# A change to a kernel

A Trainium2 kernel in raw Bass. Each change is traced through the code before it is run; then its result is given, and at the end why.

## The inputs

From the reference program:

~~~python
kernel_name = 'mk_adaln_ffn_d1_seqx_r4_d07a2f'
~~~

The reference program's inputs, by name, type and shape:

~~~text
x: float32 [64, 64, 1024]
cond_512: float32 [64, 128]
L0_cond_weights: float32 [4, 64, 64, 3]
L0_cond_biases: float32 [4, 64]
L0_cond_mod_w: float32 [4, 64, 128]
L0_cond_mod_b: float32 [4, 64]
L0_ffn_W_up: float32 [1024, 1024]
L0_ffn_gate_w: float32 [4, 1024]
L0_ffn_expert_bias: float32 [4]
L0_ffn_lora_A: float32 [4, 8, 1024]
L0_ffn_lora_B: float32 [4, 1024, 8]
~~~

## The kernel

This version passes the check below. Parts that the changes do not touch are left out, as marked.

~~~python
from contextlib import ExitStack
import concourse.bass as bass
from concourse import mybir
F32 = mybir.dt.float32
F32R = mybir.dt.float32r
ALU = mybir.AluOpType
ACT = mybir.ActivationFunctionType
AX_X = mybir.AxisListType.X
P = 128
HI, LO = 0, 1
def adaln_ffn_kernel(
    nc: bass.Bass,
    x: bass.AP,
    cond: bass.AP,
    conv_w: bass.AP,
    conv_b: bass.AP,
    mod_w: bass.AP,
    mod_b: bass.AP,
    W_up: bass.AP,
    gate_w: bass.AP,
    expert_bias: bass.AP,
    lora_A: bass.AP,
    lora_B: bass.AP,
    out: bass.AP,
):
    B, C, T = x.shape
    L, _, _, K = conv_w.shape
    D = cond.shape[1]
    E = gate_w.shape[0]
    R = lora_A.shape[1]
    ER = E * R
    PAIRS = B // 2
    S = T // 2
    SB = S // P
    CH = 2 * SB
    GA = E + ER
    NW = GA + T
    SCALE = float(1.0 / (C * K) ** 0.5)
    EPS = 1e-8
    BLUR = [0.125, 0.375, 0.375, 0.125]
    M = 6
    HB = T // P
    REG = [(0, GA + 2 * P), (GA + 2 * P, 3 * P), (GA + 5 * P, 3 * P)]
    assert C == 64 and P == 2 * C and T == 1024 and D == P and L == 4 and K == 3 and NW == 1060
    EDGES = 2
    ctx = ExitStack()
    with ctx:
        def sb(name, shape, dt=F32):
            return ctx.enter_context(nc.sbuf_tensor(name, shape, dt))
        def pb(name):
            return ctx.enter_context(nc.psum_tensor(name, [P, 512], F32))
        def sem(name):
            return ctx.enter_context(nc.semaphore(name))
# ... lines 54 to 63 left out
        b0d = sb("b0d", [P, B])
# ... lines 65 to 72 left out
        wT = sb("wT", [P, L * K, P])
        V1T = sb("V1T", [P, M, C])
        V3T = sb("V3T", [P, M, C])
# ... lines 76 to 84 left out
        WT = sb("WT", [P, 2, CH, NW], F32R)
        with ExitStack() as early:
            w_nat = early.enter_context(nc.sbuf_tensor("w_nat", [P, L, C * K], F32))
            modw_nat = early.enter_context(nc.sbuf_tensor("modw_nat", [P, 2, D], F32))
            modwT = early.enter_context(nc.sbuf_tensor("modwT", [D, L, 2, C], F32))
            s_sq = early.enter_context(nc.sbuf_tensor("s_sq", [P, L, B], F32))
        BT = sb("BT", [3 * ER, T], F32R)
        lb3 = sb("lb3", [P, HB, 3, ER], F32R)
        first_w = sb("first_w", [P, E])
        X = sb("X", [P, 2, T + 2])
        XS = sb("XS", [P, 2, 2, 3, S // 2], F32R)
        H = sb("H", [P, 2, 2 * (S + 4)])
        G = sb("G", [P, 2, 2, 3, S // 2 + 2], F32R)
        TT = sb("TT", [P, 2, 2, 4 * C], F32R)
        Q = sb("Q", [P, 2, 5 * C], F32R)
        R32 = sb("R32", [P, 12 * C])
        with ExitStack() as early:
            w2_sum = early.enter_context(nc.sbuf_tensor("w2_sum", [P, L, C], F32))
            w2_sumT = early.enter_context(nc.sbuf_tensor("w2_sumT", [C, L, P], F32))
            w_dup = early.enter_context(nc.sbuf_tensor("w_dup", [P, L * K, 2, C], F32))
            cond_nat = early.enter_context(nc.sbuf_tensor("cond_nat", [C, D], F32))
            w_blur = early.enter_context(nc.sbuf_tensor("w_blur", [C, 2, K, C], F32))
            small = early.enter_context(nc.sbuf_tensor("small", [2 * L, P], F32))
        RR = sb("RR", [P, 2, 2, 12 * C], F32R)
        mid = sb("mid", [P, S])
        with ExitStack() as edge:
            def tmp(name, shape, dt=F32):
                return edge.enter_context(nc.sbuf_tensor(name, shape, dt))
# ... lines 113 to 120 left out
        Y = sb("Y", [P, 2, S])
        YT = sb("YT", [P, 2, 2, CH, P], F32R)
        rows = sb("rows", [P, 3, T])
        OUT, XR = rows[:, 0:2, :], rows[:, 2, :]
# ... lines 125 to 132 left out
        hrB = ctx.enter_context(nc.psum_tensor("hrB", [P, 2, 512], F32))
        hB, rB = hrB[:, 0, :], hrB[:, 1, :]
        qB, yB, tB = pb("qB"), pb("yB"), pb("tB")
# ... lines 136 to 145 left out
        dve_setup = sem("dve_setup")
# ... lines 147 to 155 left out
        wT_ready = sem("wT_ready")
# ... lines 157 to 162 left out
        scales_ready = sem("scales_ready")
# ... lines 164 to 171 left out
        he_psum = sem("he_psum")
        he_ready = sem("he_ready")
        h_col_ready = sem("h_col_ready")
        ue_psum = sem("ue_psum")
        ue_ready = sem("ue_ready")
# ... lines 177 to 180 left out
        etab_ready = sem("etab_ready")
# ... lines 182 to 188 left out
        x_diff, h_psum, h_mid = sem("x_diff"), sem("h_psum"), sem("h_mid")
# ... lines 190 to 205 left out
        GA_BANK = 6
        LATE = 6
        LATE_PLACE = (2, 1, 2, 1, 2, 2)
        NB = 2 * HB - LATE + 3
        def half_of(n):
            return n if n < GA_BANK else n - 3
        def banks_to(block):
            return 2 * block + 2 + (0 if 2 * block < GA_BANK else 3)
        def pe_waits_for_bank(pe, n):
            if n - 3 in (GA_BANK + 1, GA_BANK + 2):
                pe.wait_ge(wt_hi, n - 2)
            elif n >= 3:
                pe.wait_ge(wt_lo, n - 2 - (0 if n - 3 <= GA_BANK else 2))
        def upto(i, a):
            return i * 2 + (a + 1)
        def w_up_place(part, h):
            c0, o0 = CH // 2 * (h % 2), GA + P * (h // 2)
            return WT[:, part, c0:c0 + CH // 2, o0:o0 + P]
        def col(tab, i, a):
            return tab[:, bass.ds(i * 2 + a, 1)]
# ... lines 226 to 239 left out
            def load_x(i):
                sp.dma_start(X[0:C, :, 2:T + 2], x_conv[i]).then_inc(x_landed, 16)
                sp.dma_start(X[C:P, :, 1:T + 1], x_conv[i]).then_inc(x_landed, 16)
# ... lines 243 to 259 left out
            def step(i, par, load=True, xr=True, store=True):
                if load:
                    sp.wait_ge(xs_lo, upto(i + 1, 1))
                    load_x(i + 2)
                if store:
                    sp.wait_ge(added, i * 3)
                    sp.dma_start(out_rows[i - 1], OUT[:, 1 - par, :]).then_inc(out_stored[1 - par], 16)
                if xr:
                    sp.dma_start(XR, x_rows[i]).then_inc(xr_landed, 16)
# ... lines 269 to 280 left out
        def _(pool):
# ... lines 282 to 304 left out
            def x_differences(i):
                pool.wait_ge(x_landed, i * 32 + 32)
                for d in range(2):
                    ins = nc.gpsimd.tensor_tensor(X[:, :, 2 * d + 1:T:4], X[:, :, 4 * d:4 * d + T - 3:4], X[:, :, 2:T:4],
                                                  ALU.subtract)
                ins.then_inc(x_diff, 1)
            def h_columns(i, a):
                pool.wait_ge(h_out, upto(i, a))
                nc.gpsimd.tensor_copy(H[:, a, 2:2 * S + 3:2 * S].unsqueeze(2),
                                      h_col[:, :, bass.ds(i * 2 + a, 1)]).then_inc(h_cols, 1)
            def y_columns(i, a):
                pool.wait_ge(y_out, upto(i, a))
                nc.gpsimd.tensor_copy(Y[:, a, 0:S:S - 1].unsqueeze(2),
                                      y_fix[:, 0:2, bass.ds(i * 2 + a, 1)]).then_inc(y_cols, 1)
            def step(i, ahead=True):
                for a in range(2):
                    h_columns(i, a)
                if ahead:
                    x_differences(i + 1)
                for a in range(2):
                    y_columns(i, a)
# ... lines 326 to 340 left out
            for n in range(2):
                ins = nc.gpsimd.tensor_scalar(w_blur[:, n, :, :], w_dup[0:C, K:2 * K, 0, :], 2 * BLUR[n], None, ALU.mult)
            ins.then_inc(v1n_ready, 1)
            pool.wait_ge(v1n_ready, 1)
            for j in range(4):
# ... lines 346 to 366 left out
        def _(act):
# ... lines 368 to 371 left out
            for i in range(L):
                ins = nc.scalar.activation(w_dup[:, K * i:K * i + K, :, :],
                                           wv[:, i, :, :].unsqueeze(2).broadcast_to([P, K, 2, C]), ACT.Copy)
            ins.then_inc(w_dup_ready, 1)
            act.wait_ge(w_dup_ready, 1)
            def taps(n):
                act.wait_ge(wT_psum, n + 1)
                if n == 0:
                    act.wait_ge(w2_ready, 1)
                nc.scalar.activation(wT[:, 4 * n:4 * n + 4, :], fB[n][:, :].rearrange("p (t o) -> p t o", o=P),
                                     ACT.Copy).then_inc(wT_ready, 1)
            T0, T2 = 0, 2 * K
            act.wait_ge(pool_zero, 2)
# ... lines 385 to 387 left out
            act.wait_ge(w2T_psum, 1)
            nc.scalar.activation(w2_sumT[:], hB[0:C, :].rearrange("p (i o) -> p i o", o=P), ACT.Copy).then_inc(w2T_ready, 1)
            taps(1)
            act.wait_ge(wT_ready, 1)
            for r0, c0, tab, tap in ((0, 0, 0, 0), (C, 0, 0, 1), (C, C, 0, 0), (0, 0, 1, 2), (0, C, 1, 1), (C, C, 1, 2)):
                ins = nc.scalar.activation(stat32[r0:r0 + C, tab, c0:c0 + C], wT[r0:r0 + C, T0 + tap, c0:c0 + C], ACT.Copy)
            ins.then_inc(l0_tables, 1)
            act.wait_ge(var_ready, 1)
            nc.scalar.activation(rt_tmp[:], var[:], ACT.Sqrt).then_inc(root_ready, 1)
            taps(2)
            act.wait_ge(v1_ready, 1)
            for e in range(2):
                r = slice(C * e, C * e + C)
                ins = nc.scalar.activation(stat32[r, 4:7, :].rearrange("p t (a c) -> p t a c", a=2),
                                           V1T[r, e::2, :].unsqueeze(2).broadcast_to([C, 3, 2, C]), ACT.Copy)
            ins.then_inc(act_tables, 1)
            def t_tables():
                act.wait_ge(v3_ready, 1)
                for w in range(3):
                    nc.scalar.activation(t_const[0:C, w, :], V3T[0:C, 5 - 2 * w, :], ACT.Copy)
                    ins = nc.scalar.activation(t_const[C:P, w + 1, :], V3T[C:P, 4 - 2 * w, :], ACT.Copy)
                ins.then_inc(act_tables, 1)
                act.wait_ge(act_tables, 2)
            def edge_tables():
                act.wait_ge(pool_zero, 3)
                for r0, c0, tab, tap in ((0, 0, 0, 1), (0, C, 0, 0), (C, 0, 0, 2), (C, C, 0, 1), (C, 0, 1, 0), (0, C, 2, 2)):
                    nc.scalar.activation(v_tab[r0:r0 + C, tab, c0:c0 + C], wT[r0:r0 + C, T2 + tap, c0:c0 + C], ACT.Copy)
                for e in range(2):
                    r = slice(C * e, C * e + C)
                    nc.scalar.activation(y_tab[r, 0:3, 0:C], V3T[r, e::2, :], ACT.Copy)
                    tail = nc.scalar.activation(y_tab[r, 1:4, C:P], V3T[r, e::2, :], ACT.Copy)
                tail.then_inc(etab_ready, 1)
            def split_x(i, a, first=False):
                act.wait_ge(x_diff, i + 1)
                if not first:
                    act.wait_ge(h_psum, i)
                nc.scalar.activation(XS[:, a, HI, :, :], X[:, a, 1:T + 1].rearrange("p (m g) -> p g m", g=4)[:, 0:3, :],
                                     ACT.Copy, scale=col(s0, i, a)).then_inc(xs_hi, 1)
            def scale_t(i, a, first=False):
                if not first:
                    act.wait_ge(q_psum, upto(i, a) - 2)
                nc.scalar.activation(TT[:, a, HI, :], t_const[:], ACT.Copy, scale=col(E3, i, a)).then_inc(t_hi, 1)
            def h_from_psum(i):
                act.wait_ge(h_psum, i + 1)
                nc.scalar.activation(mid[:], yB[:], ACT.Copy).then_inc(h_mid, 1)
            def q_split(i, a):
                act.wait_ge(q_psum, upto(i, a))
                if not isinstance(i, int) or i or a:
                    act.wait_ge(r_psum, upto(i, a) - 1)
                nc.scalar.activation(Q[:, HI, :], qB[:, 0:5 * C], ACT.Copy, scale=col(E2, i, a)).then_inc(q_hi, 1)
            def h_split(i, a, first=False):
                act.wait_ge(h_diff, upto(i, a))
                if not first:
                    act.wait_ge(y_psum, upto(i, a) - 2)
                nc.scalar.activation(G[:, a, HI, :, 0:S // 2 + 1],
                                     H[:, a, 1:2 * S + 5].rearrange("p (m g) -> p g m", g=4)[:, 0:3, :],
                                     ACT.Copy).then_inc(h_hi, 1)
            def r_from_psum(i, a):
                act.wait_ge(r_psum, upto(i, a))
                if not isinstance(i, int) or i or a:
                    act.wait_ge(r_lo, upto(i, a) - 1)
                if not isinstance(i, int) or i or a:
                    act.wait_ge(r_lo, upto(i, a) - 1)
                nc.scalar.activation(R32[0:C, 0:7 * C], rB[0:C, 0:7 * C], ACT.Copy,
                                     scale=E1[0:C, bass.ds(i * 2 + a, 1)]).then_inc(r_lower, 1)
            def r_split(i, a, first=False):
                act.wait_ge(r_sum, upto(i, a))
                if not first:
                    act.wait_ge(y_psum, upto(i, a) - 2)
                nc.scalar.activation(RR[:, a, HI, :], R32[:], ACT.Copy).then_inc(r_hi, 1)
            def y_from_psum(i, a):
                act.wait_ge(y_psum, upto(i, a))
                if a:
                    act.wait_ge(y_out, upto(i, 0))
                nc.scalar.activation(mid[:, 0:S // 2], hB[:, 0:S // 2], ACT.Identity,
                                     scale=d_all[:, 3, bass.ds(i * 2 + a, 1)],
                                     bias=y_fix[:, 2, bass.ds(i * 2 + a, 1)]).then_inc(y_x2, 1)
            def yt_out(i, a, par, wait=True):
                act.wait_ge(yt_psum, upto(i, a))
                if wait:
                    act.wait_ge(f_psum, i * 3 - 3)
                nc.scalar.activation(YT[:, par, HI, :, C * a:C * a + C],
                                     tB[:, :].rearrange("p (c o) -> p c o", o=C), ACT.Copy).then_inc(yt_hi, 1)
            def step(i, par, conv=True, ffn=True, ahead=True, late=False):
                if conv:
                    q_split(i, 0)
                if ffn:
                    yt_out(i - 1, 1, 1 - par, wait=not (isinstance(i, int) and i <= 2))
                if conv:
                    h_from_psum(i)
                    if late:
                        late_bank(0)
                        late_bank(1)
                    h_split(i, 0)
                    if late:
                        late_bank(2)
                        late_bank(3)
                    r_from_psum(i, 0)
                    q_split(i, 1)
                    if late:
                        late_bank(4)
                    r_split(i, 0)
                    h_split(i, 1)
                    if ahead:
                        scale_t(i + 1, 0)
                    r_from_psum(i, 1)
                    r_split(i, 1)
                    if late:
                        late_bank(5)
                    y_from_psum(i, 0)
                if ffn:
                    act.wait_ge(zt_psum, i)
                    nc.scalar.activation(zT[:], tB[0:3 * ER, 0:P], ACT.Copy).then_inc(zt_ready, 1)
                if conv:
                    if ahead:
                        split_x(i + 1, 0)
                        split_x(i + 1, 1)
                    yt_out(i, 0, par, wait=not (isinstance(i, int) and i < 2))
                    y_from_psum(i, 1)
                    if ahead:
                        scale_t(i + 1, 1)
            def w_bank(n0, n1):
                for n in range(n0, n1):
                    act.wait_ge(wt_psum, n + 1)
                    if n == GA_BANK:
                        dst, src = WT[:, HI, :, 0:GA], fB[n % 3][:, 0:CH * GA].rearrange("p (c o) -> p c o", o=GA)
                    elif n in (GA_BANK + 1, GA_BANK + 2):
                        h0 = 512 * (n - GA_BANK - 1)
                        dst, src = BT[:, h0:h0 + 512], fB[n % 3][0:3 * ER, :]
                    else:
                        dst, src = w_up_place(HI, half_of(n)), fB[n % 3][:, :].rearrange("p (c o) -> p c o", o=P)
                    nc.scalar.activation(dst, src, ACT.Copy).then_inc(wt_hi, 1)
            def late_bank(m):
                act.wait_ge(wt_psum, NB + m + 1)
                nc.scalar.activation(w_up_place(HI, half_of(NB + m)), fB[LATE_PLACE[m]][:, :].rearrange("p (c o) -> p c o", o=P),
                                     ACT.Copy).then_inc(wt_hi, 1)
            act.wait_ge(pool_zero, 3)
            act.wait_ge(act_tables, 1)
            act.wait_ge(l0_sum, 1)
            nc.scalar.activation(stat[:, HI, :, :], stat32[:], ACT.Copy).then_inc(stat_hi, 1)
            act.wait_ge(s0_ready, 1)
            split_x(0, 0, first=True)
            split_x(0, 1, first=True)
            w_bank(0, 2)
            t_tables()
            act.wait_ge(scales_ready, 1)
            scale_t(0, 0, first=True)
            w_bank(2, 3)
            scale_t(0, 1, first=True)
            h_from_psum(0)
            q_split(0, 0)
            act.wait_ge(wT_ready, 3)
            edge_tables()
            w_bank(3, 5)
            r_from_psum(0, 0)
            q_split(0, 1)
            r_split(0, 0, first=True)
            h_split(0, 0, first=True)
            w_bank(5, 6)
            r_from_psum(0, 1)
            h_split(0, 1, first=True)
            r_split(0, 1, first=True)
            w_bank(6, 8)
            split_x(1, 0)
            scale_t(1, 0)
            w_bank(8, 9)
            act.wait_ge(edges_ready, 1)
            y_from_psum(0, 0)
            w_bank(9, 10)
            split_x(1, 1)
            yt_out(0, 0, 0, wait=False)
            w_bank(10, 11)
            y_from_psum(0, 1)
            scale_t(1, 1)
            w_bank(11, NB)
            step(1, 1, late=True)
            with act.Fori(0, (PAIRS - 4) // 2) as k:
                step(k * 2 + 2, 0)
                step(k * 2 + 3, 1)
            step(PAIRS - 2, 0)
            step(PAIRS - 1, 1, ahead=False)
            step(PAIRS, 0, conv=False)
        @block.vector
        def _(dve):
            done = [0]
            def link(ins):
                done[0] += 1
                ins.then_inc(dve_setup, 1)
                dve.wait_ge(dve_setup, done[0])
            dve.wait_ge(modT_psum, 1)
            nc.vector.tensor_copy(condT[:], qB[:, 0:B])
            for half in range(2):
                ins = nc.vector.tensor_copy(modwT[:, :, half, :], qB[:, P:P + L * C].rearrange("p (i c) -> p i c", c=C))
            ins.then_inc(modT_ready, 1)
            dve.wait_ge(l_w, 32)
            flat = w_nat[:, :, :].rearrange("p i n -> p (i n)")
# ... lines 584 to 599 left out
            dve.wait_ge(pool_zero, 2)
            dve.wait_ge(wT_ready, 2)
            def blur_1(j):
                return nc.vector.scalar_tensor_tensor(V1T[:, 3 - j:6 - j, :], wT[:, K:2 * K, 0:C], 2 * BLUR[j],
                                                      V1T[:, 3 - j:6 - j, :], ALU.mult, ALU.add)
# ... lines 605 to 610 left out
            blur_1(3).then_inc(v1_ready, 1)
            dve.wait_ge(v1_ready, 1)
            dve.wait_ge(var_ready, 1)
            dve.wait_ge(root_ready, 1)
            link(nc.vector.reciprocal(d_all[:], rt_tmp[:]))
            def over(tab, n, rows=slice(0, P)):
                t = tab[rows, :]
                return t.unsqueeze(1).broadcast_to([t.shape[0], n, B])
            def edge_h():
                for side in range(EDGES):
                    dve.wait_ge(he_psum, side + 1)
                    link(nc.vector.tensor_tensor(h_raw[:, side, :, :], (tB, yB)[side][:, 0:5 * B].rearrange("p (t b) -> p t b", b=B),
                                                 over(b0d, 5), ALU.add))
                    p0 = 1 - side
                    nc.vector.tensor_tensor(h_edge_s[:, side, p0:p0 + 5, :], h_raw[0:C, side, :, :],
                                            over(E1, 5, slice(0, C)), ALU.mult).then_inc(he_ready, 1)
                nc.vector.tensor_copy(h_col[0:C, 1, :], h_raw[0:C, 1, 4, :])
                nc.vector.tensor_copy(h_col[C:P, 0, :], h_raw[C:P, 0, 0, :]).then_inc(h_col_ready, 1)
            def edge_u():
                for side in range(EDGES):
                    dve.wait_ge(ue_psum, side + 1)
                    p0 = 1 - side
                    u = u_edge[:, side, p0:p0 + 4, :]
                    link(nc.vector.tensor_tensor(u, (tB, yB)[side][:, 0:4 * B].rearrange("p (t b) -> p t b", b=B),
                                                 over(E2, 4), ALU.mult))
                    link(nc.vector.tensor_tensor(u, u, over(u_bias, 4), ALU.add))
                nc.vector.tensor_tensor(u_edge[0:C, 0, 1, :], u_edge[0:C, 0, 1, :], u_bias8[0:C, :], ALU.subtract)
                nc.vector.tensor_tensor(u_edge[C:P, 1, 3, :], u_edge[C:P, 1, 3, :], u_bias8[C:P, :],
                                        ALU.subtract).then_inc(ue_ready, 1)
            def edge_v():
                dve.wait_ge(ve_psum, 1)
                for side in range(EDGES):
                    p0 = 1 - side
                    v = v_edge[:, side, p0:p0 + 3, :]
                    link(nc.vector.tensor_tensor(v, tB[:, 3 * B * side:3 * B * side + 3 * B].rearrange("p (t b) -> p t b", b=B),
                                                 over(E3, 3), ALU.mult))
                    nc.vector.tensor_tensor(v, v, over(v_bias, 3), ALU.add)
                link(nc.vector.tensor_tensor(v_int[:], tB[:, 6 * B:7 * B], E3[:], ALU.mult))
                nc.vector.tensor_tensor(v_int[:], v_int[:], v_bias[:], ALU.add).then_inc(ve_ready, 1)
            def edge_y():
                dve.wait_ge(ye_psum, 1)
                d3 = d_all[:, 3, :].unsqueeze(1).broadcast_to([P, 3, B])
                link(nc.vector.tensor_tensor(y_fix[:], tB[:, 0:3 * B].rearrange("p (t b) -> p t b", b=B), d3, ALU.mult))
                nc.vector.tensor_scalar(y_fix[:], y_fix[:], smallT[:, L + 3:L + 4], None, ALU.add).then_inc(edges_ready, 1)
            def split_x(i, a):
                dve.wait_ge(xs_hi, upto(i, a))
                nc.vector.scalar_tensor_tensor(XS[:, a, LO, :, :],
                                               X[:, a, 1:T + 1].rearrange("p (m g) -> p g m", g=4)[:, 0:3, :], col(s0, i, a),
                                               XS[:, a, HI, :, :].bitcast(F32), ALU.mult, ALU.subtract).then_inc(xs_lo, 1)
            def scale_t(i, a):
                dve.wait_ge(t_hi, upto(i, a))
                nc.vector.scalar_tensor_tensor(TT[:, a, LO, :], t_const[:, :, :].rearrange("p w o -> p (w o)"), col(E3, i, a),
                                               TT[:, a, HI, :].bitcast(F32), ALU.mult, ALU.subtract).then_inc(t_lo, 1)
            def h_from_psum(i, a):
                dve.wait_ge(h_mid, i + 1)
                n = S // 2
                nc.vector.scalar_tensor_tensor(H[:, a, 2:2 * S + 2:2].rearrange("p (m f) -> p f m", f=2),
                                               hrB[:, :, n * a:n * a + n], col(b0d, i, a),
                                               mid[:, n * a:n * a + n].unsqueeze(1).broadcast_to([P, 2, n]),
                                               ALU.add, ALU.add).then_inc(h_out, 1)
            def q_split(i, a):
                dve.wait_ge(q_hi, upto(i, a))
                nc.vector.scalar_tensor_tensor(Q[:, LO, :], qB[:, 0:5 * C], col(E2, i, a),
                                               Q[:, HI, :].bitcast(F32), ALU.mult, ALU.subtract).then_inc(q_lo, 1)
            def h_differences(i, a):
                dve.wait_ge(h_cols, upto(i, a))
                for d in range(2):
                    ins = nc.vector.tensor_tensor(H[:, a, 2 * d + 1:2 * S + 4:4], H[:, a, 4 * d:4 * d + 2 * S + 1:4],
                                                  H[:, a, 2:2 * S + 3:4], ALU.subtract)
                ins.then_inc(h_diff, 1)
            def h_split(i, a):
                dve.wait_ge(h_hi, upto(i, a))
                n = S // 2 + 1
                nc.vector.tensor_tensor(G[:, a, LO, :, 0:n], H[:, a, 1:2 * S + 5].rearrange("p (m g) -> p g m", g=4)[:, 0:3, :],
                                        G[:, a, HI, :, 0:n].bitcast(F32), ALU.subtract).then_inc(h_lo, 1)
            def r_from_psum(i, a):
                dve.wait_ge(r_psum, upto(i, a))
                if not isinstance(i, int) or i or a:
                    dve.wait_ge(r_lo, upto(i, a) - 1)
                nc.vector.tensor_scalar(R32[C:P, C:8 * C], rB[C:P, 0:7 * C], E1[C:P, bass.ds(i * 2 + a, 1)], None,
                                        ALU.mult).then_inc(r_upper, 1)
                dve.wait_ge(r_upper, upto(i, a))
                dve.wait_ge(r_lower, upto(i, a))
                r = R32[:, 0:8 * C].rearrange("p (n t c) -> p n t c", n=2, t=2)
                nc.vector.tensor_tensor(R32[:, 8 * C:12 * C].rearrange("p (n c) -> p n c", n=2), r[:, :, 0, :], r[:, :, 1, :],
                                        ALU.add).then_inc(r_sum, 1)
            def r_split(i, a):
                dve.wait_ge(r_hi, upto(i, a))
                nc.vector.tensor_tensor(RR[:, a, LO, :], R32[:], RR[:, a, HI, :].bitcast(F32), ALU.subtract).then_inc(r_lo, 1)
            def y_from_psum(i, a, first=False):
                dve.wait_ge(y_x2, upto(i, a))
                if not first:
                    dve.wait_ge(yt_psum, upto(i, a) - 2)
                nc.vector.scalar_tensor_tensor(Y[:, a, :].rearrange("p (m f) -> p f m", f=2),
                                               yB[:, :].rearrange("p (f m) -> p f m", f=2),
                                               d_all[:, 3, bass.ds(i * 2 + a, 1)],
                                               mid[:, 0:S // 2].unsqueeze(1).broadcast_to([P, 2, S // 2]),
                                               ALU.mult, ALU.add).then_inc(y_out, 1)
            def yt_out(i, a, par):
                dve.wait_ge(yt_hi, upto(i, a))
                nc.vector.tensor_tensor(YT[:, par, LO, :, C * a:C * a + C], tB[:, :].rearrange("p (c o) -> p c o", o=C),
                                        YT[:, par, HI, :, C * a:C * a + C].bitcast(F32), ALU.subtract).then_inc(yt_lo, 1)
# ... lines 713 to 731 left out
            def add(j, r, par, k, first=False):
                dve.wait_ge(f_psum, j * 3 + (r + 1))
                if r == 0:
                    dve.wait_ge(xr_landed, j * 16 + 16)
                    if not first:
                        dve.wait_ge(out_stored[par], k * 16)
                n0, n = REG[r]
                lo = max(n0, GA)
                nc.vector.tensor_tensor(OUT[:, par, lo - GA:n0 + n - GA], fB[r][:, lo - n0:n],
                                        XR[:, lo - GA:n0 + n - GA], ALU.add).then_inc(added, 1)
            def step(i, par, k, conv=True, ffn=True, ahead=True, late=False):
                kf = k - 1 + par
                if conv:
                    q_split(i, 0)
                if ffn:
                    yt_out(i - 1, 1, 1 - par)
                if conv:
                    if late:
                        late_bank(0)
                        late_bank(1)
                    h_from_psum(i, 0)
                    h_from_psum(i, 1)
                    h_differences(i, 0)
                    h_differences(i, 1)
                    h_split(i, 0)
                    if late:
                        late_bank(2)
                        late_bank(3)
                    r_from_psum(i, 0)
                    q_split(i, 1)
                    if late:
                        late_bank(4)
                    r_split(i, 0)
                    h_split(i, 1)
                    if ahead:
                        scale_t(i + 1, 0)
                    r_from_psum(i, 1)
                if ffn:
                    route(i - 1)
                if conv:
                    r_split(i, 1)
                    if late:
                        late_bank(5)
                    y_from_psum(i, 0)
                    if ahead:
                        split_x(i + 1, 0)
                        split_x(i + 1, 1)
                    yt_out(i, 0, par)
                if ffn:
                    for r in range(2):
                        add(i - 1, r, 1 - par, kf, first=isinstance(i, int) and i <= 2)
                if conv:
                    y_from_psum(i, 1)
                if ffn:
                    add(i - 1, 2, 1 - par, kf)
                if conv and ahead:
                    scale_t(i + 1, 1)
            def w_bank(n0, n1):
                for n in range(n0, n1):
                    dve.wait_ge(wt_hi, n + 1)
                    if n == GA_BANK:
                        lo, hi = WT[:, LO, :, 0:GA], WT[:, HI, :, 0:GA]
                        src = fB[n % 3][:, 0:CH * GA].rearrange("p (c o) -> p c o", o=GA)
                    elif n in (GA_BANK + 1, GA_BANK + 2):
                        continue
                    else:
                        lo, hi = w_up_place(LO, half_of(n)), w_up_place(HI, half_of(n))
                        src = fB[n % 3][:, :].rearrange("p (c o) -> p c o", o=P)
                    nc.vector.tensor_tensor(lo, src, hi.bitcast(F32), ALU.subtract).then_inc(wt_lo, 1)
            def late_bank(m):
                dve.wait_ge(wt_hi, NB + m + 1)
                nc.vector.tensor_tensor(w_up_place(LO, half_of(NB + m)), fB[LATE_PLACE[m]][:, :].rearrange("p (c o) -> p c o", o=P),
                                        w_up_place(HI, half_of(NB + m)).bitcast(F32), ALU.subtract).then_inc(wt_lo, 1)
            dve.wait_ge(stat_hi, 1)
            for tabs in (slice(0, 2), slice(7, 8)):
                ins = nc.vector.tensor_tensor(stat[:, LO, tabs, :], stat32[:, tabs, :], stat[:, HI, tabs, :].bitcast(F32),
                                              ALU.subtract)
            ins.then_inc(stat_lo, 1)
            split_x(0, 0)
            split_x(0, 1)
            dve.wait_ge(wT_ready, 3)
            def blur_3(j):
                return nc.vector.scalar_tensor_tensor(V3T[:, j:j + 3, :], wT[:, 3 * K:4 * K, 0:C], BLUR[j],
                                                      V3T[:, j:j + 3, :], ALU.mult, ALU.add)
# ... lines 816 to 819 left out
            nc.vector.scalar_tensor_tensor(d_all[:], rt_tmp[:], 1.5, d_all[:], ALU.add, ALU.mult)
            link(blur_3(2))
            blur_3(3).then_inc(v3_ready, 1)
            nc.vector.scalar_tensor_tensor(E1[:], d_all[:, 0, :], SCALE, d_all[:, 1, :], ALU.mult, ALU.mult)
            nc.vector.tensor_tensor(b0d[:], var[:, 0, :], d_all[:, 0, :], ALU.mult)
            nc.vector.tensor_tensor(E2[:], s2[:], s_all[:, 1, :], ALU.mult)
            nc.vector.tensor_tensor(E3[:], s3[:], d_all[:, 2, :], ALU.mult)
            link(nc.vector.tensor_scalar(u_bias8[:], u_bias[:], BLUR[0], None, ALU.mult))
            nc.vector.tensor_scalar(b0d[:], b0d[:], smallT[:, L:L + 1], None, ALU.mult).then_inc(scales_ready, 1)
            w_bank(0, 1)
            scale_t(0, 0)
            w_bank(1, 2)
            w_bank(2, 3)
            scale_t(0, 1)
            h_from_psum(0, 0)
            h_from_psum(0, 1)
            q_split(0, 0)
            edge_h()
            w_bank(3, 4)
            r_from_psum(0, 0)
            q_split(0, 1)
            h_differences(0, 0)
            r_split(0, 0)
            w_bank(4, 5)
            edge_u()
            h_split(0, 0)
            h_differences(0, 1)
            w_bank(5, 6)
            r_from_psum(0, 1)
            edge_v()
            h_split(0, 1)
            r_split(0, 1)
            w_bank(6, 7)
            edge_y()
            split_x(1, 0)
            scale_t(1, 0)
            y_from_psum(0, 0, first=True)
            w_bank(9, 10)
            split_x(1, 1)
            yt_out(0, 0, 0)
            w_bank(10, 11)
            y_from_psum(0, 1, first=True)
            scale_t(1, 1)
            w_bank(11, NB)
            dve.wait_ge(l_ga, 48)
            step(1, 1, 0, late=True)
            step(2, 0, 1)
            with dve.Fori(0, (PAIRS - 4) // 2) as k:
                step(k * 2 + 3, 1, k + 1)
                step(k * 2 + 4, 0, k + 2)
            step(PAIRS - 1, 1, PAIRS // 2 - 1, ahead=False)
            step(PAIRS, 0, PAIRS // 2, conv=False)
        @block.tensor
        def _(pe):
# ... lines 874 to 886 left out
            def taps(n):
                for t in range(4):
                    mm = pe.transpose(fB[n][:, P * t:P * t + P],
                                      w_dup[:, 4 * n + t, :, :].rearrange("p a c -> p (a c)"), ident[:])
                mm.then_inc(wT_psum, 1)
# ... lines 892 to 897 left out
            taps(1)
            pe.wait_ge(s_ready, 1)
            pe.wait_ge(w2T_ready, 1)
            for i in range(L):
                mm = pe.matmul(yB[:, B * i:B * i + B], w2_sumT[:, i, :], s_sq[0:C, i, :], start=True, stop=True)
            mm.then_inc(d_psum, 1)
            taps(2)
            def edge_h():
                pe.wait_ge(xs_edge_ready, 1)
                pe.wait_ge(h_mid, 1)
                for side in range(EDGES):
                    for k in range(K):
                        mm = pe.matmul((tB, yB)[side][:, 0:5 * B], wT[0:C, k, :], xs_edge[:, side, k:k + 5, :],
                                       start=(k == 0), stop=(k == K - 1))
                    mm.then_inc(he_psum, 1)
            def edge_u():
                pe.wait_ge(v1n_ready, 5)
                for side in range(EDGES):
                    pe.wait_ge(he_ready, side + 1)
                    for k in range(3):
                        mm = pe.matmul((tB, yB)[side][:, 0:4 * B], V1n[:, 2 * k:2 * k + 2, :].rearrange("p a c -> p (a c)"),
                                       h_edge_s[:, side, 2 - k:6 - k, :], start=(k == 0), stop=(k == 2))
                    mm.then_inc(ue_psum, 1)
            def edge_v():
                pe.wait_ge(etab_ready, 1)
                pe.wait_ge(ue_ready, 1)
                for n, at in enumerate((1, 0, 2)):
                    for side in range(EDGES):
                        pe.matmul(tB[:, 3 * B * side:3 * B * side + 3 * B], v_tab[:, n, :], u_edge[:, side, at:at + 3, :],
                                  start=(n == 0 and side == 0), stop=(n == 2), skip_group_check=True)
                    mm = pe.matmul(tB[:, 6 * B:7 * B], v_tab[:, n, :], u_bias[:], start=False, stop=(n == 2),
                                   skip_group_check=True)
                mm.then_inc(ve_psum, 1)
            def edge_y():
                pe.wait_ge(ve_ready, 1)
                for j in range(4):
                    pe.matmul(tB[:, 0:2 * B], y_tab[:, j, :], v_edge[:, :, j, :], start=(j == 0), stop=(j == 3),
                              skip_group_check=True)
                    mm = pe.matmul(tB[:, 2 * B:3 * B], y_tab[:, j, :], v_int[:], start=False, stop=(j == 3),
                                   skip_group_check=True)
                mm.then_inc(ye_psum, 1)
            PASS = ((HI, HI), (HI, LO), (LO, HI))
            FP = 3 * CH
            def conv_h(i, first=False):
                pe.wait_ge(xs_lo, upto(i, 1))
                if not first:
                    pe.wait_ge(y_out, i * 2)
                for dst, tab, g in ((hB, 0, 0), (yB, 7, 1), (rB, 1, 2)):
                    for n, (w, m) in enumerate(PASS):
                        mm = pe.matmul(dst[:, :], stat[:, w, tab, :], XS[:, :, m, g, :], start=(n == 0), stop=(n == 2))
                mm.then_inc(h_psum, 1)
            def make_q(i, a, first=False):
                pe.wait_ge(t_lo, upto(i, a))
                if not first or a:
                    pe.wait_ge(q_lo, upto(i, a) - 1)
                for n, (w, m) in enumerate(PASS):
                    for t in range(2):
                        mm = pe.matmul(qB[:, C * t:C * t + 4 * C], stat[:, w, 2 + t, :], TT[:, a, m, :],
                                       start=(n == 0 and t == 0), stop=(n == 2), skip_group_check=True)
                mm.then_inc(q_psum, 1)
            def make_r(i, a):
                pe.wait_ge(q_lo, upto(i, a))
                if a:
                    pe.wait_ge(r_lower, upto(i, 0))
                    pe.wait_ge(r_upper, upto(i, 0))
                else:
                    pe.wait_ge(h_out, upto(i, 1))
                for n, (w, m) in enumerate(PASS):
                    for t in range(3):
                        mm = pe.matmul(rB[:, C * t:C * t + 5 * C], stat[:, w, 4 + t, :], Q[:, m, :],
                                       start=(n == 0 and t == 0), stop=(n == 2), skip_group_check=True)
                mm.then_inc(r_psum, 1)
            def conv_y(i, a):
                pe.wait_ge(r_lo, upto(i, a))
                pe.wait_ge(h_lo, upto(i, a))
                if a:
                    pe.wait_ge(y_out, upto(i, 0))
                N = S // 2
                for dst, taps, g in ((yB[:, 0:N], (3, 1), 0), (yB[:, N:S], (2, 0), 2), (hB[:, 0:N], (5, 4), 1)):
                    for n, (w, m) in enumerate(PASS):
                        for t in range(2):
                            mm = pe.matmul(dst, RR[:, a, w, P * taps[t]:P * taps[t] + P], G[:, a, m, g, t:t + N],
                                           start=(n == 0 and t == 0 and g != 2), stop=(n == 2 and t == 1),
                                           skip_group_check=(g != 1))
                mm.then_inc(y_psum, 1)
            def turn_y(i, a, first=False, z=True):
                pe.wait_ge(y_cols, upto(i, a))
                if not first or a:
                    pe.wait_ge(yt_lo, upto(i, a) - 1)
                if z:
                    pe.wait_ge(zt_ready, i)
                for s in range(SB):
                    mm = pe.transpose(tB[:, P * s:P * s + P], Y[:, a, P * s:P * s + P], ident[:])
                mm.then_inc(yt_psum, 1)
            def ffn(j, r, par, first_product, end, first=False):
                if first_product == 0:
                    if not first:
                        pe.wait_ge(added, j * 3 - (2 - r))
                    pe.wait_ge(yt_lo, upto(j, 1))
                n0, n = REG[r]
                for k in range(first_product, end):
                    c, (w, m) = k // 3, PASS[k % 3]
                    mm = pe.matmul(fB[r][:, 0:n], YT[:, par, w, c, :], WT[:, m, c, n0:n0 + n],
                                   start=(k == 0), stop=(k == FP - 1))
                return mm
            def turn_z(j):
                pe.wait_ge(zm_ready, j + 1)
                pe.wait_ge(yt_lo, upto(j, 1))
                pe.transpose(tB[0:3 * ER, 0:P], zm3[:, :, :].rearrange("p a z -> p (a z)").bitcast(F32),
                             ident[:]).then_inc(zt_psum, 1)
            def low_rank(j, r):
                n0, n = REG[r]
                lo = max(n0, GA)
                pe.matmul(fB[r][:, lo - n0:n], zT[:], BT[:, lo - GA:n0 + n - GA], start=False, stop=True,
                          skip_group_check=True).then_inc(f_psum, 1)
            def step(i, par, conv=True, do_ffn=True, first=False):
                ffn_first = isinstance(i, int) and i == 1
                j, q = i - 1, 1 - par
                if conv:
                    make_q(i, 0, first)
                if do_ffn:
                    turn_y(j, 1, z=False)
                if conv:
                    conv_h(i, first)
                if do_ffn:
                    if ffn_first:
                        pe.wait_ge(wt_hi, NB)
                        pe.wait_ge(wt_lo, NB - 2)
                        late_bank(0)
                        late_bank(1)
                    ffn(j, 0, q, 0, FP, ffn_first).then_inc(z_psum, 1)
                    if ffn_first:
                        late_bank(2)
                        late_bank(3)
                if conv:
                    make_r(i, 0)
                    make_q(i, 1)
                if do_ffn:
                    if ffn_first:
                        late_bank(4)
                        pe.wait_ge(wt_lo, NB - 2 + 4)
                    ffn(j, 1, q, 0, FP // 2, ffn_first)
                if conv:
                    make_r(i, 1)
                if do_ffn:
                    ffn(j, 1, q, FP // 2, FP, ffn_first)
                    if ffn_first:
                        late_bank(5)
                if conv:
                    conv_y(i, 0)
                if do_ffn:
                    turn_z(j)
                    if ffn_first:
                        pe.wait_ge(wt_lo, NB - 2 + LATE)
                    ffn(j, 2, q, 0, FP // 2 + 1, ffn_first)
                    pe.wait_ge(zt_ready, i)
                    low_rank(j, 0)
                    low_rank(j, 1)
                if conv:
                    turn_y(i, 0)
                    conv_y(i, 1)
                if do_ffn:
                    ffn(j, 2, q, FP // 2 + 1, FP, ffn_first)
                    low_rank(j, 2)
            def w_up_bank(h, dst):
                ob = h // 2
                pe.wait_ge(l_wup[ob % 3], 16 * (ob // 3 + 1))
                for t in range(CH // 2):
                    c = CH // 2 * (h % 2) + t
                    t0 = 2 * P * (c // 2) + c % 2
                    mm = pe.transpose(dst[:, P * t:P * t + P], wup_nat[:, ob % 3, t0:t0 + 2 * P - 1:2], ident[:])
                return mm
            def w_bank(n0, n1):
                for n in range(n0, n1):
                    pe_waits_for_bank(pe, n)
                    if n == GA_BANK:
                        pe.wait_ge(l_ga, 48)
                        for c in range(CH):
                            t0 = 2 * P * (c // 2) + c % 2
                            mm = pe.transpose(fB[n % 3][:, GA * c:GA * c + GA], ga_nat[:, t0:t0 + 2 * P - 1:2],
                                              ident[0:GA, 0:GA])
                    elif n in (GA_BANK + 1, GA_BANK + 2):
                        pe.wait_ge(lb3_ready, 1)
                        for t in range(4):
                            g = 4 * (n - GA_BANK - 1) + t
                            mm = pe.transpose(fB[n % 3][0:3 * ER, P * t:P * t + P],
                                              lb3[:, g, :, :].rearrange("p a z -> p (a z)").bitcast(F32), ident[:])
                    else:
                        mm = w_up_bank(half_of(n), fB[n % 3])
                    mm.then_inc(wt_psum, 1)
            def late_bank(m):
                before = [k for k in range(m) if LATE_PLACE[k] == LATE_PLACE[m]]
                if before:
                    pe.wait_ge(wt_lo, NB - 2 + before[-1] + 1)
                w_up_bank(half_of(NB + m), fB[LATE_PLACE[m]]).then_inc(wt_psum, 1)
            pe.wait_ge(wT_ready, 3)
            w_bank(0, 3)
            pe.wait_ge(stat_lo, 1)
            conv_h(0, True)
            pe.wait_ge(stat_lo_qr, 1)
            make_q(0, 0, True)
            edge_h()
            w_bank(3, 5)
            make_r(0, 0)
            make_q(0, 1)
            edge_u()
            w_bank(5, 6)
            make_r(0, 1)
            edge_v()
            w_bank(6, 8)
            pe.wait_ge(ue_ready, 1)
            conv_y(0, 0)
            edge_y()
            w_bank(8, 10)
            pe.wait_ge(edges_ready, 1)
            turn_y(0, 0, True, z=False)
            w_bank(10, 11)
            conv_y(0, 1)
            w_bank(11, NB)
            step(1, 1)
            with pe.Fori(0, (PAIRS - 2) // 2) as k:
                step(k * 2 + 2, 0)
                step(k * 2 + 3, 1)
            step(PAIRS, 0, conv=False)
_INS = ["x", "cond_512", "L0_cond_weights", "L0_cond_biases", "L0_cond_mod_w", "L0_cond_mod_b", "L0_ffn_W_up",
        "L0_ffn_gate_w", "L0_ffn_expert_bias", "L0_ffn_lora_A", "L0_ffn_lora_B"]
def kernel(**inputs):
    import numpy as _np
# ... lines 1126 to 1130 left out
    for name in _INS:
        a = _np.ascontiguousarray(inputs[name])
        arrays[f"in_{name}_dram"] = a
        args.append(nc.dram_tensor(f"in_{name}_dram", a.shape, _mybir.dt.from_np(a.dtype), kind="ExternalInput").ap())
    out = nc.dram_tensor("out_dram", inputs["x"].shape, _mybir.dt.float32, kind="ExternalOutput").ap()
# ... lines 1136 to 1139 left out
~~~

## The check

Each version is built for the chip and then run in the instruction-level simulator with its race detector on. The run must end, and the outputs must be finite and agree with the reference within bounds. A version can fail by a data race, a semaphore race, a deadlock, NaN or inf, wrong values, a read of memory that it has not written, or a refusal by the build. The simulator fills memory that was never written with NaN and refuses most reads of bytes that still belong to an earlier tile.

## Change 1, to the kernel above

~~~diff
--- before.py
+++ after.py
@@ -408,15 +408,17 @@
                     ins = nc.scalar.activation(t_const[C:P, w + 1, :], V3T[C:P, 4 - 2 * w, :], ACT.Copy)
                 ins.then_inc(act_tables, 1)
                 act.wait_ge(act_tables, 2)
-            def edge_tables():
+            def v_table():
                 act.wait_ge(pool_zero, 3)
                 for r0, c0, tab, tap in ((0, 0, 0, 1), (0, C, 0, 0), (C, 0, 0, 2), (C, C, 0, 1), (C, 0, 1, 0), (0, C, 2, 2)):
-                    nc.scalar.activation(v_tab[r0:r0 + C, tab, c0:c0 + C], wT[r0:r0 + C, T2 + tap, c0:c0 + C], ACT.Copy)
+                    ins = nc.scalar.activation(v_tab[r0:r0 + C, tab, c0:c0 + C], wT[r0:r0 + C, T2 + tap, c0:c0 + C], ACT.Copy)
+                ins.then_inc(etab_ready, 1)
+            def y_table():
                 for e in range(2):
                     r = slice(C * e, C * e + C)
                     nc.scalar.activation(y_tab[r, 0:3, 0:C], V3T[r, e::2, :], ACT.Copy)
-                    tail = nc.scalar.activation(y_tab[r, 1:4, C:P], V3T[r, e::2, :], ACT.Copy)
-                tail.then_inc(etab_ready, 1)
+                    ins = nc.scalar.activation(y_tab[r, 1:4, C:P], V3T[r, e::2, :], ACT.Copy)
+                ins.then_inc(etab_ready, 1)
             def split_x(i, a, first=False):
                 act.wait_ge(x_diff, i + 1)
                 if not first:
@@ -528,36 +530,36 @@
             act.wait_ge(s0_ready, 1)
             split_x(0, 0, first=True)
             split_x(0, 1, first=True)
-            w_bank(0, 2)
+            w_bank(0, 1)
+            act.wait_ge(wT_ready, 3)
+            v_table()
             t_tables()
             act.wait_ge(scales_ready, 1)
             scale_t(0, 0, first=True)
-            w_bank(2, 3)
-            scale_t(0, 1, first=True)
+            w_bank(1, 3)
             h_from_psum(0)
             q_split(0, 0)
-            act.wait_ge(wT_ready, 3)
-            edge_tables()
-            w_bank(3, 5)
+            scale_t(0, 1, first=True)
+            y_table()
             r_from_psum(0, 0)
             q_split(0, 1)
+            h_split(0, 0, first=True)
             r_split(0, 0, first=True)
-            h_split(0, 0, first=True)
-            w_bank(5, 6)
+            w_bank(3, 4)
             r_from_psum(0, 1)
             h_split(0, 1, first=True)
             r_split(0, 1, first=True)
-            w_bank(6, 8)
-            split_x(1, 0)
-            scale_t(1, 0)
-            w_bank(8, 9)
+            w_bank(4, 5)
             act.wait_ge(edges_ready, 1)
             y_from_psum(0, 0)
-            w_bank(9, 10)
+            w_bank(5, 6)
+            split_x(1, 0)
+            yt_out(0, 0, 0, wait=False)
+            y_from_psum(0, 1)
+            w_bank(6, 7)
             split_x(1, 1)
-            yt_out(0, 0, 0, wait=False)
-            w_bank(10, 11)
-            y_from_psum(0, 1)
+            scale_t(1, 0)
+            w_bank(7, 11)
             scale_t(1, 1)
             w_bank(11, NB)
             step(1, 1, late=True)
@@ -619,7 +621,7 @@
             def edge_h():
                 for side in range(EDGES):
                     dve.wait_ge(he_psum, side + 1)
-                    link(nc.vector.tensor_tensor(h_raw[:, side, :, :], (tB, yB)[side][:, 0:5 * B].rearrange("p (t b) -> p t b", b=B),
+                    link(nc.vector.tensor_tensor(h_raw[:, side, :, :], (tB, qB)[side][:, 0:5 * B].rearrange("p (t b) -> p t b", b=B),
                                                  over(b0d, 5), ALU.add))
                     p0 = 1 - side
                     nc.vector.tensor_tensor(h_edge_s[:, side, p0:p0 + 5, :], h_raw[0:C, side, :, :],
@@ -826,39 +828,37 @@
             nc.vector.tensor_tensor(E3[:], s3[:], d_all[:, 2, :], ALU.mult)
             link(nc.vector.tensor_scalar(u_bias8[:], u_bias[:], BLUR[0], None, ALU.mult))
             nc.vector.tensor_scalar(b0d[:], b0d[:], smallT[:, L:L + 1], None, ALU.mult).then_inc(scales_ready, 1)
-            w_bank(0, 1)
+            edge_h()
             scale_t(0, 0)
-            w_bank(1, 2)
-            w_bank(2, 3)
-            scale_t(0, 1)
             h_from_psum(0, 0)
             h_from_psum(0, 1)
             q_split(0, 0)
-            edge_h()
-            w_bank(3, 4)
+            w_bank(0, 2)
+            edge_u()
+            w_bank(2, 3)
+            scale_t(0, 1)
+            h_differences(0, 0)
             r_from_psum(0, 0)
             q_split(0, 1)
-            h_differences(0, 0)
+            h_split(0, 0)
             r_split(0, 0)
-            w_bank(4, 5)
-            edge_u()
-            h_split(0, 0)
+            edge_v()
             h_differences(0, 1)
-            w_bank(5, 6)
+            w_bank(3, 4)
             r_from_psum(0, 1)
-            edge_v()
             h_split(0, 1)
             r_split(0, 1)
+            edge_y()
+            w_bank(4, 5)
+            y_from_psum(0, 0, first=True)
+            w_bank(5, 6)
+            split_x(1, 0)
+            yt_out(0, 0, 0)
+            y_from_psum(0, 1, first=True)
             w_bank(6, 7)
-            edge_y()
-            split_x(1, 0)
+            split_x(1, 1)
             scale_t(1, 0)
-            y_from_psum(0, 0, first=True)
-            w_bank(9, 10)
-            split_x(1, 1)
-            yt_out(0, 0, 0)
-            w_bank(10, 11)
-            y_from_psum(0, 1, first=True)
+            w_bank(9, 11)
             scale_t(1, 1)
             w_bank(11, NB)
             dve.wait_ge(l_ga, 48)
@@ -904,14 +904,14 @@
             taps(2)
             def edge_h():
                 pe.wait_ge(xs_edge_ready, 1)
-                pe.wait_ge(h_mid, 1)
                 for side in range(EDGES):
                     for k in range(K):
-                        mm = pe.matmul((tB, yB)[side][:, 0:5 * B], wT[0:C, k, :], xs_edge[:, side, k:k + 5, :],
+                        mm = pe.matmul((tB, qB)[side][:, 0:5 * B], wT[0:C, k, :], xs_edge[:, side, k:k + 5, :],
                                        start=(k == 0), stop=(k == K - 1))
                     mm.then_inc(he_psum, 1)
             def edge_u():
                 pe.wait_ge(v1n_ready, 5)
+                pe.wait_ge(h_mid, 1)
                 for side in range(EDGES):
                     pe.wait_ge(he_ready, side + 1)
                     for k in range(3):
@@ -930,6 +930,7 @@
                 mm.then_inc(ve_psum, 1)
             def edge_y():
                 pe.wait_ge(ve_ready, 1)
+                pe.wait_ge(etab_ready, 2)
                 for j in range(4):
                     pe.matmul(tB[:, 0:2 * B], y_tab[:, j, :], v_edge[:, :, j, :], start=(j == 0), stop=(j == 3),
                               skip_group_check=True)
@@ -1092,28 +1093,25 @@
                 w_up_bank(half_of(NB + m), fB[LATE_PLACE[m]]).then_inc(wt_psum, 1)
             pe.wait_ge(wT_ready, 3)
             w_bank(0, 3)
+            edge_h()
             pe.wait_ge(stat_lo, 1)
             conv_h(0, True)
             pe.wait_ge(stat_lo_qr, 1)
+            pe.wait_ge(he_ready, 2)
             make_q(0, 0, True)
-            edge_h()
-            w_bank(3, 5)
+            edge_u()
             make_r(0, 0)
             make_q(0, 1)
-            edge_u()
-            w_bank(5, 6)
+            w_bank(3, 4)
+            edge_v()
             make_r(0, 1)
-            edge_v()
-            w_bank(6, 8)
-            pe.wait_ge(ue_ready, 1)
             conv_y(0, 0)
             edge_y()
-            w_bank(8, 10)
+            w_bank(4, 6)
             pe.wait_ge(edges_ready, 1)
             turn_y(0, 0, True, z=False)
-            w_bank(10, 11)
             conv_y(0, 1)
-            w_bank(11, NB)
+            w_bank(6, NB)
             step(1, 1)
             with pe.Fori(0, (PAIRS - 2) // 2) as k:
                 step(k * 2 + 2, 0)
~~~

### Trace

1. The hunks in order.
- ACT: `edge_tables` splits into `v_table` and `y_table`; each increments `etab_ready`. Buffers v_tab, y_tab, wT, V3T.
- ACT start-up order: bank copies move later; `scale_t(0, 1)`, `split_x(1, ·)`, `scale_t(1, 0)` and `yt_out(0, 0)` move.
- DVE `edge_h`: the side 1 source becomes qB instead of yB.
- DVE start-up order: `edge_h()` comes right after the `scales_ready` increment; banks, `edge_u`, `edge_v` and others move.
- PE `edge_h`: `pe.wait_ge(h_mid, 1)` goes, side 1 writes qB. PE `edge_u` gains that wait. PE `edge_y` gains `etab_ready` 2.
- PE start-up order: `edge_h` before `conv_h(0)`, a wait `he_ready` 2 before `make_q(0, 0)`, banks later.

2. `etab_ready` counts. `v_table` takes it to 1, `y_table` to 2, both from ACT in program order. PE `edge_v` waits 1 and reads v_tab only. `edge_y` waits 2 and reads y_tab. v_tab reads wT after `act.wait_ge(wT_ready, 3)`. y_tab reads V3T after `t_tables` passed `v3_ready`. `y_table` no longer waits on `pool_zero` itself, but `v_table` did so earlier on the same engine. Covered.

3. qB as scratch. Does `make_q(0, 0)` overwrite it before DVE has read it? PE waits `he_ready` 2, whose second increment comes from the multiply after the linked read of qB. That line closes it. Earlier setup use of qB is read by DVE before `modT_ready`; the PE setup lines consuming it are left out, so nothing is claimed there.

4. yB in `edge_u`. Side 1 writes yB after `conv_h(0)` left its middle result there. ACT copies that to mid and increments `h_mid`; the moved wait orders the write behind the copy. `conv_y(0, 0)` writes yB later; `edge_v` on PE already waited `ue_ready`, which follows the DVE reads. The removed direct `ue_ready` wait is therefore covered.

5. Does the removed `h_mid` wait in PE `edge_h` carry any other order? On the old path, `h_mid` came from ACT after `act.wait_ge(scales_ready, 1)`. DVE also waited `h_mid` in `h_from_psum(0, 0)` before `edge_h`. Thus `h_mid` ≥ 1 on DVE implied that the DVE write counted by `scales_ready` had completed. That write is
`nc.vector.tensor_scalar(b0d[:], b0d[:], smallT[:, L:L + 1], None, ALU.mult).then_inc(scales_ready, 1)`.

6. In the new order the next DVE data instruction is in `edge_h`, after `dve.wait_ge(he_psum, 1)`:
`link(nc.vector.tensor_tensor(h_raw[:, side, :, :], ..., over(b0d, 5), ALU.add))`.
It reads all of b0d. What orders this behind the b0d write? `link` waits after its own instruction, so the first trip's link cannot help. The preceding link, on u_bias8, was issued before the b0d write: it covers the first b0d product, E1, E2 and E3, but not the second b0d write.

7. Does `he_psum` 1 imply `scales_ready` 1? PE reaches its increment through `wT_ready` 3, `w_bank(0, 3)` (for n = 0, 1, 2 `pe_waits_for_bank` waits on nothing; `l_wup` counts loads), and `xs_edge_ready` 1. The producer of xs_edge lies in left-out lines. Its operands wT and xs_edge contain nothing derived from b0d or the final scales as far as is printed. The visible waits on `scales_ready` are only ACT's, and PE `edge_h` waits on nothing ACT does after that point. On the printed lines no path carries it.

8. Is same-engine order enough? The Trainium skill states that the Vector engine's drain does not make a same-engine read after write safe, and that a consecutive pair without a semaphore was measured stale; a semaphore or an intervening DVE instruction removes the measured staleness. Here the write and the read are consecutive Vector instructions, and the wait between them is on PE's semaphore, not on the write. PE may have met `he_psum` 1 long before, since its matmuls do not await the DVE scales. The kernel's own `link` after u_bias8, and the one between the h_raw write and its multiply, show how such pairs are ordered elsewhere.

9. Remaining operands of `edge_h`: E1 was written before the u_bias8 link, so the wait in `link` covers it. h_raw is read after its link. Side 1 reads b0d after side 0's link, which counts an instruction later than the b0d write on the in-order engine. Only the first read is exposed. `scale_t(0, 0)` afterwards reads E3, covered both ways.

10. Deadlock walk. ACT: bank 0, v_table, t_tables (v3_ready from DVE, whose earlier `split_x(0, ·)` needs xs_hi, already issued), scale_t. DVE: edge_h needs PE's edge_h, which precedes `conv_h`. PE: `make_q(0, 0)` needs t_lo 1 and he_ready 2, both from DVE without further need of PE. `edge_u` needs h_mid 1 (ACT after banks 1, 2, already produced on PE). `make_r(0, 0)` needs q_lo 1 and h_out 2. `make_q(0, 1)` needs t_lo 2: DVE gets there after `w_bank(0, 2)`, `edge_u`, `w_bank(2, 3)`, with ACT's `scale_t(0, 1)` following `q_split(0, 0)`. `w_bank(3, 4)` needs wt_lo 1, present. No cycle.

11. Later part. PE banks 4 and 5 need wt_lo 2 and 3, available. Bank 6 needs wt_lo 4, which DVE's `w_bank(3, 4)` supplies; bank 7 needs 5, bank 8 needs 6, bank 9 needs 7, bank 10 needs wt_hi 8. ACT's `w_bank(7, 11)` supplies hi 8 to 11. DVE skips 7 and 8 both before and after, and `w_bank(9, 11)` keeps the sequence of low counts. The xs_hi order stays (1,0) then (1,1). For mid, `y_from_psum(0, 1)` still waits `y_out` 1. These places hold.

12. Weighing: the reordering is otherwise consistent. The exposed place is the first DVE read of b0d in `edge_h`, behind a write no wait covers; the old protection went through `h_mid`. A hidden wait behind `xs_edge_ready` could cover it but nothing printed suggests one. The forecast is that the race detector reports b0d as a data race; stale values would be a consequence behind it.

Verdict before the run: it fails with a data race (chance of passing: 10 in 100).

### Result

The version failed with a data race.

~~~text
RaceCondition: Single-core race (core 0)
READ(b0d) without proper synchronization with prior op WRITE(b0d) which is DVE instruction #39, but this READ is only synchronized with DVE instructions through #38.
Prior Instruction I-899 : DVE TensorScalarPtr wait:S[dve_setup]>=12 out=[dt.float32@b0d_set:[[64, 128], [1, 64]]] in=[dt.float32@b0d_set:[[64, 128], [1, 64]], dt.float32@smallT_set+4:[[8, 128], [1, 1]]] op0=AluOpType.mult reverse0=False op1=AluOpType.bypass reverse1=False apply_transpose=False is_tensor_scalar_addr=False is_scalar_tensor_tensor=False is_tensor_tensor_scan=False negate_second_output=False  update:S[scales_ready]++1
Current Instruction I-901 : DVE TensorTensor wait:S[he_psum]>=1 out=[dt.float32@h_raw_set:[[640, 128], [1, 320]]] in=[dt.float32@tB_set:[[512, 128], [1, 320]], dt.float32@b0d_set:[[64, 128], [0, 5], [1, 64]]] op=AluOpType.add  update:S[dve_setup]++1
~~~

## Trying a fix

Steps 5 to 8 found this fault. I-899 is the b0d write, `DVE instruction #39`, that increments `scales_ready`; I-901 is side 0's addition, waiting only `he_psum` 1. Its cover ends at `#38`, the u_bias8 link with `dve_setup` 12. DVE needs `scales_ready` 1 before `edge_h()`.

~~~diff
--- before.py
+++ after.py
@@ -829,4 +829,5 @@
             link(nc.vector.tensor_scalar(u_bias8[:], u_bias[:], BLUR[0], None, ALU.mult))
             nc.vector.tensor_scalar(b0d[:], b0d[:], smallT[:, L:L + 1], None, ALU.mult).then_inc(scales_ready, 1)
+            dve.wait_ge(scales_ready, 1)
             edge_h()
             scale_t(0, 0)
~~~

The wait follows its own producer and covers the final b0d write before both sides of `edge_h`. No count or allocation changes, and the producer needs nothing that comes after the wait, so no cycle arises. Operands such as E1 already stand behind the u_bias8 link. The remaining risk is a second fault hidden by this early stop, likely in left-out setup uses of tB or qB. The printed bank and edge counts agree, which favours a pass. Chance of passing: 84 in 100.

The patched version passed the check.

The run confirms that one wait between the `b0d` write and `edge_h()` is enough for the simulator; the patched version was not run on a chip. The patch cures the fault: the wait is on the write's own increment. It gives up only issuing `edge_h` before that write completes, and keeps every reordering. Moving the final `b0d` multiply ahead of the linked `u_bias8` instruction would not be a substitute: the multiply reads the first `b0d` product, and that link is the wait which orders the product before it.

## Why change 1 failed

The deciding rule, from the message and the Trainium skill, is that the Vector engine's issue order and drain do not make a same-engine read after write safe. Before the change `h_mid` was not the only cover: `scale_t(0, 0)` on DVE waits `t_hi` 1, which ACT increments after its own `scales_ready` wait. The change moved `edge_h()` in front of that wait too.

Harm on a chip is possible but not shown. The skill's measured stale reads are of a per-partition scalar and of a written tile's tail, while this read starts at column 0 and may be delayed by `he_psum`.

The trace in hindsight. The forecast of the trace was right, and steps 5 and 6 decided it. Steps 5 and 12 are incomplete: they name only `h_mid` as the old protection and miss the `t_hi` wait of `scale_t(0, 0)`, which already implied `scales_ready`.

Step 7 rested partly on left-out lines, the producer of `xs_edge`; the failing run settles that doubt, since nothing behind `he_psum` carried the `b0d` write. The deadlock and bank counts of steps 10 and 11 agree with the code on recount: bank 9 needs `wt_lo` 7, bank 10 `wt_hi` 8, bank 12 `wt_lo` 8.

The patched version, which differs by one wait, supports the closings of steps 2 to 4, 10 and 11 in the simulator only. It does not test step 9's claim that only the first read is exposed, because the added wait covers the side 1 read too. The try's doubt about left-out setup uses of tB and qB did not come true in the check.

To carry over. When a reordering takes away a wait that stood between a producer and its consumer on the Vector engine, check that a remaining wait or an explicit drain still implies that the producer has completed, a wait through the producer's own increment or that of a later compute instruction on the same engine; a `link` issued before the producer covers only what came earlier.
